# A change to a kernel

A Trainium2 kernel in raw Bass. Each change is traced through the code before it is run; then its result is given, and at the end why.

## The inputs

From the reference program:

~~~python
kernel_name = 'mk_decoder_preln_d4_seqx_r8_9bbc5f'
~~~

The reference program's inputs, by name, type and shape:

~~~text
x: float32 [8, 128, 128]
ctx_2048: float32 [8, 120, 256]
mask_BxS2_if0: int32 [8, 120]
mask_BxS2_ik0: int32 [8, 120]
L0_attn_W_Q: float32 [128, 128]
L0_attn_W_K: float32 [128, 128]
L0_attn_W_V: float32 [128, 128]
L0_attn_W_O: float32 [128, 128]
L0_xattn_W_in: float32 [128, 128]
L0_xattn_b_in: float32 [128]
L0_xattn_g_res: float32 [128]
L0_xattn_g_init: float32 [256]
L0_ffn_gate_w: float32 [128, 8]
L0_ffn_gate_b: float32 [8]
L0_ffn_w1: float32 [8, 128, 512]
L0_ffn_b1: float32 [8, 512]
L0_ffn_w2: float32 [8, 512, 128]
L0_ffn_b2: float32 [8, 128]
L1_attn_ln1_g: float32 [128]
L1_attn_ln1_b: float32 [128]
L1_attn_ln2_g: float32 [128]
L1_attn_ln2_b: float32 [128]
L1_attn_W1: float32 [128, 512]
L1_attn_b1: float32 [512]
L1_attn_W2: float32 [512, 128]
L1_attn_b2: float32 [128]
L1_xattn_b: float32 [1]
L1_ffn_router_w: float32 [8, 128]
L1_ffn_router_b: float32 [8]
L1_ffn_lang_w: float32 [4, 128]
L1_ffn_lang_b: float32 [4]
L1_ffn_w1: float32 [8, 128, 512]
L1_ffn_b1: float32 [8, 512]
L1_ffn_w2: float32 [8, 512, 128]
L1_ffn_b2: float32 [8, 128]
L2_attn_W_in: float32 [128, 512]
L2_attn_conv_w: float32 [4, 256, 256]
L2_attn_conv_b: float32 [256]
L2_attn_W_x: float32 [256, 96]
L2_attn_W_dt: float32 [64, 256]
L2_attn_b_dt: float32 [256]
L2_attn_A_log: float32 [256, 16]
L2_attn_D: float32 [256]
L2_attn_W_out: float32 [256, 128]
L2_xattn_Wq: float32 [128, 1024]
L2_xattn_Wkv: float32 [256, 2048]
L2_xattn_null_kv: float32 [2, 64]
L2_xattn_Wout: float32 [1024, 128]
L2_xattn_ln_scale: float32 [128]
L2_xattn_ln_bias: float32 [128]
L2_ffn_shared_w1: float32 [256, 128]
L2_ffn_shared_w2: float32 [128, 256]
L2_ffn_expert_w1: float32 [8, 256, 128]
L2_ffn_expert_w2: float32 [8, 128, 256]
L2_ffn_router_w: float32 [8, 128]
L2_ffn_ln_gamma: float32 [128]
L2_ffn_ln_beta: float32 [128]
L3_attn_w_qkv: float32 [128, 384]
L3_attn_w_out: float32 [128, 128]
L3_xattn_W_in: float32 [128, 128]
L3_xattn_b_in: float32 [128]
L3_xattn_g_res: float32 [128]
L3_xattn_g_init: float32 [256]
L3_ffn_Wg: float32 [128, 8]
L3_ffn_bg: float32 [8]
L3_ffn_W1: float32 [8, 128, 512]
L3_ffn_b1: float32 [8, 512]
L3_ffn_W2: float32 [8, 512, 128]
L3_ffn_b2: float32 [8, 128]
~~~

## The kernel

This version passes the check below. Parts that the changes do not touch are left out, as marked.

~~~python
from contextlib import ExitStack
import numpy as np
import concourse.bass as bass
from concourse import mybir
F32 = mybir.dt.float32
F32R = mybir.dt.float32r
BF16 = mybir.dt.bfloat16
I32 = mybir.dt.int32
U16 = mybir.dt.uint16
ACT = mybir.ActivationFunctionType
ALU = mybir.AluOpType
AX = mybir.AxisListType
P = 128
B, S, D = 8, 128, 128
TOK = B * S
M, CTX = 120, 256
# ... lines 17 to 19 left out
NEG = -1e30
# ... lines 21 to 27 left out
        self.sem, self.total = sem, 0
    def take(self, count):
        base = self.total
        self.total += count
        return Share(self.sem, base)
class Share:
    def __init__(self, sem, base):
        self.sem, self.base = sem, base
    def upto(self, n):
        return self.sem, n + self.base
class Chain:
    def __init__(self, eng, sem):
        self.eng, self.sem, self.base, self.n = eng, sem, 0, 0
        self.i, self.per = None, 0
    def step(self, ins):
        ins.then_inc(self.sem, 1)
        self.n += 1
# ... lines 45 to 50 left out
    def link(self, ins):
        self.step(ins)
        self.settle()
# ... lines 54 to 58 left out
def strided(flat, n, step, width):
    return bass.AP(tensor=flat.tensor, offset=flat.offset, ap=[flat.ap[0], [step, n], [1, width]])
# ... lines 61 to 65 left out
class Norm:
# ... lines 67 to 71 left out
    def variance(self, dve, h):
        k, q = self.k, slice(4 * h, 4 * h + 4)
        k.dchain.settle()
# ... lines 75 to 79 left out
    def normal(self, dve, h, bs=None):
        k = self.k
        dve.wait_ge(*self.rstd_ready.upto(h + 1))
        for b in bs or range(4 * h, 4 * h + 4):
            dve.tensor_scalar(k.xn[:, b, :], self.src[:, b, :], k.mv[:, b, 0:1], k.rstd[:, b:b + 1],
                              ALU.subtract, ALU.mult).then_inc(self.xn_ready.sem, 1)
# ... lines 86 to 100 left out
def token_stats(k, dve, src, bs):
    for b in bs:
        k.dchain.step(dve.bn_stats(k.bn[:, b, :], src[:, b, :]))
    k.dchain.settle()
    for b in bs:
        k.dchain.step(dve.bn_aggr(k.mv[:, b, :], k.bn[:, b, :]))
# ... lines 107 to 132 left out
class Attention:
    STEPS = 2 * B
    def __init__(self, k, norm, turn, kind, setup=None, behind=None, mixture=None):
        self.k, self.norm, self.turn, self.kind = k, norm, turn, kind
        self.setup, self.behind, self.mixture = setup, behind, mixture
# ... lines 138 to 170 left out
    def tensor(self, pe, tail=None):
        k = self.k
        if self.kind == "rope":
            self.project(pe)
            k.arrived(pe, "masks")
# ... lines 176 to 245 left out
        at = slice(h * HALF, (h + 1) * HALF)
# ... lines 247 to 256 left out
    def scores(self, pe, s):
# ... lines 258 to 271 left out
        for o in out if mask else ():
            if self.kind == "context":
                pe.matmul(o, k.three, bcast(k.key16[:, b * M:(b + 1) * M], 1, self.per), start=True, stop=False)
# ... lines 275 to 340 left out
    def first_parts(self, dve):
# ... lines 342 to 348 left out
        self.query_key_parts(dve, k.dchain, 0)
        self.key_blocks(dve, 0)
    def vector(self, dve, after, tail=None):
        k, c = self.k, self.k.dchain
        if self.kind == "rope":
            self.keys(dve, 0)
# ... lines 355 to 357 left out
            self.keys(dve, 1)
# ... lines 359 to 406 left out
    def keys(self, dve, h):
        k = self.k
        four = lambda v: v.rearrange("p (b t) -> p b t", t=S)
        for j in range(2):
# ... lines 411 to 413 left out
            k.dchain.step(dve.tensor_tensor(four(k.terms[h][:, q]), four(k.ps[:, 4 * h + 2 * j, :]),
# ... lines 415 to 417 left out
    def rotated(self, eng, c, h):
# ... lines 419 to 421 left out
        for j, dst in enumerate((k.q_all, k.k_all)):
            c.step(eng.tensor_tensor(dst[:, h * HALF:(h + 1) * HALF], k.terms[h][:, 2 * j * HALF:(2 * j + 1) * HALF],
# ... lines 424 to 446 left out
    def outputs_normal(self, dve, b):
        k, c = self.k, self.k.dchain
# ... lines 449 to 466 left out
    def pool(self, pool, after, first, then=None):
        k, c = self.k, self.k.pchain
# ... lines 469 to 535 left out
    def parts(self, eng, c, b, v, n, high, low):
        c.link(eng.tensor_copy(high[:, 0:n], v[:, b * n:(b + 1) * n]))
        c.link(eng.tensor_tensor(low[:, 0:n], v[:, b * n:(b + 1) * n], high[:, 0:n].bitcast(F32), ALU.subtract))
# ... lines 539 to 610 left out
class Experts:
# ... lines 612 to 673 left out
    def sync(self, sp, w1, w2, before=()):
# ... lines 675 to 705 left out
    def spread_gate(self, sp, n):
# ... lines 707 to 712 left out
        row = k.gate_rows[self.kind][e, 4 * h:4 * h + 4, :].rearrange("t s -> (t s)")
        sp.dma_start(k.gate_wide[i % 4], bcast(row, 0, P)).then_inc(self.gate_in[i % 4].sem, 16)
# ... lines 715 to 770 left out
    def biases(self, pe):
        k = self.k
        pe.wait_ge(*self.wT_ready.upto(1))
        k.arrived(pe, "b2")
# ... lines 775 to 845 left out
        at = self.order[n][1] * HALF + j * P
# ... lines 847 to 903 left out
    def split_x(self, dve, h):
        dve.wait_ge(*self.turn.xT_ready.upto(h + 1))
        self.split(dve, self.k.dchain, self.k.xnT, self.x_high, self.x_low, h * HALF).then_inc(self.x_split.sem, 1)
    def vector(self, dve, after=None, done=None, last=None):
        k, c = self.k, self.k.dchain
# ... lines 909 to 955 left out
    def lows(self, dve, n):
        k, i = self.k, self.place(n)
        before = [m for m in range(n) if self.crosses(m)]
        for c in (0, 2):
# ... lines 960 to 962 left out
            dve.tensor_tensor(k.h_low[(2 * i + c // 2) % 3], self.hT[n % 2][:, c:c + 2, :],
                              k.h_high[n % 2][:, c:c + 2, :].bitcast(F32), ALU.subtract).then_inc(self.low_ready.sem, 1)
    def split_w2(self, dve, chain, e):
# ... lines 966 to 968 left out
        dve.tensor_tensor(k.w2_low[p], k.w2[p], k.w2_high[p].bitcast(F32), ALU.subtract).then_inc(self.w2_split[p].sem, 1)
    def add_across(self, dve, n):
        k, c = self.k, self.k.dchain
# ... lines 972 to 980 left out
        if not first:
            ins = dve.tensor_tensor(total, total, k.gated, ALU.add)
# ... lines 983 to 986 left out
    def fold(self, dve, h):
        k = self.k
        dve.wait_ge(*self.sum_turned.upto(h + 1))
        k.dchain.link(dve.tensor_tensor(k.x[:, 4 * h:4 * h + 4, :], k.x[:, 4 * h:4 * h + 4, :],
                                        k.ps[:, 6 + h, :].rearrange("s (b d) -> s b d", d=D), ALU.add))
    def split(self, eng, chain, v, high, low, at):
        cols = slice(at, at + HALF)
        chain.link(eng.tensor_copy(high[:, cols], v[:, cols]))
        return eng.tensor_tensor(low[:, cols], v[:, cols], high[:, cols].bitcast(F32), ALU.subtract)
    def first_weights(self, pool):
        for e in (0, 1) if self.routed else (1,):
            self.split_w1(pool, self.k.pchain, e)
# ... lines 999 to 1002 left out
    def add(self, dve, n, acc):
# ... lines 1004 to 1008 left out
        if self.kind == "dense":
            ins = dve.tensor_tensor(acc[:, 4 * h:4 * h + 4, :], bcast(k.dense_b2, 1, 4),
                                    k.ps[:, 4 + n % 2, :].rearrange("s (b d) -> s b d", d=D), ALU.add)
        elif e == "shared":
            ins = dve.tensor_tensor(acc[:, 4 * h:4 * h + 4, :], acc[:, 4 * h:4 * h + 4, :],
                                    k.ps[:, 4 + n % 2, :].rearrange("s (b d) -> s b d", d=D), ALU.add)
        else:
            for j in range(4):
# ... lines 1017 to 1020 left out
                ins = dve.scalar_tensor_tensor(acc[:, t, :], k.ps[:, self.bank(n, j), j * P:(j + 1) * P],
# ... lines 1022 to 1026 left out
    def route(self, dve):
        k, c = self.k, self.k.dchain
# ... lines 1029 to 1043 left out
        if self.kind == "gelu":
# ... lines 1045 to 1047 left out
            dve.tensor_tensor(G4, G4, bcast(k.peak[:, :], 2, 4), ALU.subtract).then_inc(self.l_ready.sem, 1)
# ... lines 1049 to 1057 left out
        c.link(dve.tensor_tensor(L, L, bcast(k.peak[:, :], 2, 8), ALU.subtract))
        c.link(dve.tensor_scalar(L, L, -104.0, None, ALU.max))
        mine, other = bcast(L, 3, 8), bcast(L, 2, 8)
        c.step(dve.tensor_tensor(k.more[:, :, :, :], other, mine, ALU.is_gt))
# ... lines 1062 to 1078 left out
    def bit_ranks(self, dve, h):
        k, c, q = self.k, self.k.dchain, slice(4 * h, 4 * h + 4)
        L, peak, more, same = k.logit[:, q, :], k.peak[:, q], k.more[:, q, :, :], k.same[:, q, :, :]
# ... lines 1082 to 1085 left out
        c.link(dve.tensor_tensor(L, L, bcast(peak, 2, 8), ALU.subtract))
        c.link(dve.tensor_scalar(L, L, -104.0, None, ALU.max))
        mine, other = bcast(L, 3, 8), bcast(L, 2, 8)
        c.step(dve.tensor_tensor(more, other, mine, ALU.is_gt))
# ... lines 1090 to 1093 left out
    def bit_gates(self, dve, h):
        k, c, q = self.k, self.k.dchain, slice(4 * h, 4 * h + 4)
# ... lines 1096 to 1102 left out
class Depool:
    def __init__(self, k, norm, turn, w_inT, setup=None):
        self.k, self.norm, self.turn, self.w_inT, self.setup = k, norm, turn, w_inT, setup
        self.banks = (2, 3) if setup else (1, PT0 + 1)
        self.y_done = k.sig["dp_y_done"].take(2)
    def tensor_pooled(self, pe, h):
        k = self.k
        if self.setup:
            k.arrived(pe, "wide")
# ... lines 1112 to 1124 left out
    def add(self, dve, h):
        k = self.k
        dve.wait_ge(*self.y_done.upto(h + 1))
        k.dchain.link(dve.tensor_tensor(k.x[:, 4 * h:4 * h + 4, :], k.x[:, 4 * h:4 * h + 4, :],
                                        k.ps[:, self.banks[h], :].rearrange("s (b d) -> s b d", d=D), ALU.add))
class AfterNorm:
# ... lines 1131 to 1143 left out
    def variance(self, dve, h):
        k, q = self.k, slice(4 * h, 4 * h + 4)
        k.dchain.settle()
        dve.tensor_scalar(k.var_eps[:, q], k.mv[:, q, 1], self.eps, None, ALU.add).then_inc(self.var_ready.sem, 1)
    def centre(self, dve, h, bs=None):
        k = self.k
        for b in bs or range(4 * h, 4 * h + 4):
            k.dchain.step(dve.scalar_tensor_tensor(k.xn[:, b, :], k.r[:, b, :], k.mv[:, b, 0:1], self.gain,
                                                   ALU.subtract, ALU.mult))
# ... lines 1153 to 1155 left out
    def add_of(self, dve, h, bs):
        k, c = self.k, self.k.dchain
# ... lines 1158 to 1160 left out
        for b in bs:
            c.step(dve.scalar_tensor_tensor(k.x[:, b, :], k.xn[:, b, :], k.rstd[:, b:b + 1], k.x[:, b, :], ALU.mult, ALU.add))
        c.settle()
        token_stats(k, dve, k.x, bs)
class Mamba:
# ... lines 1166 to 1217 left out
    def tensor(self, pe, beside):
        k = self.k
        k.arrived(pe, "mamba")
# ... lines 1221 to 1268 left out
    def tensor_win(self, pe):
        k = self.k
        k.arrived(pe, "mamba")
# ... lines 1272 to 1309 left out
    def pad_rest(self, dve, h):
        k, t = self.k, self.turn
        at = (slice(None), slice(4 * h, 4 * h + 4), slice(self.K - 1, self.K - 1 + P))
        dve.wait_ge(*t.xT_ready.upto(h + 1))
        dve.tensor_tensor(k.pad_low[at], k.ps[:, t.banks[h], :].rearrange("p (b t) -> p b t", t=P),
                          k.pad_high[at].bitcast(F32), ALU.subtract).then_inc(self.low_ready.sem, 1)
    def pool_split(self, pool, ffn):
# ... lines 1317 to 1321 left out
        k.arrived(pool, "mamba")
        k.pchain.link(pool.tensor_copy(k.taps_high, taps))
        pool.wait_ge(*ffn.o_done.upto(ffn.items - 1))
        pool.tensor_tensor(k.taps_low, taps, k.taps_high.bitcast(F32), ALU.subtract).then_inc(self.weights_split.sem, 1)
        k.pchain.link(pool.tensor_copy(k.win_high, win))
        pool.tensor_tensor(k.win_low, win, k.win_high.bitcast(F32), ALU.subtract).then_inc(self.weights_split.sem, 1)
# ... lines 1328 to 1345 left out
    def spread_rows(self, pe, s, bank):
        k = self.k
        for h in range(2):
            m = pe.matmul(k.ps[:, bank + h, :], self.row(s % self.N), k.bc_full[:, h * HALF:(h + 1) * HALF], start=True, stop=True)
        m.then_inc(self.b_done.sem, 1)
    def row(self, j):
        return self.k.fold[:, j:j + 1].to_broadcast([P, P])
    def spread_c(self, pe, s):
# ... lines 1354 to 1356 left out
        at = self.N + s % self.N
        for h in range(2):
            m = pe.matmul(k.ps[:, 2 + h, :], self.row(at), k.bc_full[:, h * HALF:(h + 1) * HALF], start=True, stop=True)
# ... lines 1360 to 1424 left out
    def scalar_rates(self, act):
        k = self.k
        k.arrived(act, "mamba")
# ... lines 1428 to 1448 left out
        at = slice(h * HALF, (h + 1) * HALF)
# ... lines 1450 to 1464 left out
    def vector(self, dve, after, beside):
        k, c_ = self.k, self.k.dchain
        dve.wait_ge(*self.a_exp.upto(1))
        c_.step(dve.tensor_scalar(k.a_neg[:, :], k.a_exp[:, :, :].rearrange("p c n -> p (c n)"), -1.0, None, ALU.mult))
# ... lines 1469 to 1502 left out
    def rest_of(self, dve, h):
        k = self.k
        at = slice(h * HALF, (h + 1) * HALF)
        dve.wait_ge(*self.bc_rounded.upto(h + 1))
        dve.tensor_tensor(k.bc_low[:, at], k.ps[96:128, 4 + h, :], k.bc_low[:, at].bitcast(F32), ALU.subtract)\
            .then_inc(self.bc_ready.sem, 1)
    def driven(self, dve, c, h):
        k, at = self.k, slice(h * HALF, (h + 1) * HALF)
# ... lines 1511 to 1518 left out
    def gated(self, dve):
        k, c_ = self.k, self.k.dchain
# ... lines 1521 to 1532 left out
    def pool(self, pool):
        k = self.k
        same = k.ident[:, 0:B * (self.K - 1)].rearrange("p (b t) -> p b t", b=B)
        for v in (k.pad_high, k.pad_low):
            t = pool.tensor_tensor(v[:, :, 0:self.K - 1], same, same, ALU.subtract)
# ... lines 1538 to 1543 left out
        for s in range(self.steps):
# ... lines 1545 to 1556 left out
            if s == self.N + 1:
                pool.wait_ge(*self.y_read.upto(2))
                v = k.yg[:, 0, :].rearrange("p (b t) -> p b t", t=S)
                k.pchain.step(pool.tensor_tensor(v, v, bcast(k.s_last[:, 0, :], 2, S), ALU.add))
            if s == self.N + 3:
                pool.wait_ge(*self.gate_ready.upto(4))
                k.pchain.settle()
# ... lines 1564 to 1569 left out
class WideCross:
# ... lines 1571 to 1604 left out
    def pool(self, pool, norm, after):
        k = self.k
        pool.wait_ge(*self.turn.xT_ready.upto(2))
        k.arrived(pool, "null_k")
# ... lines 1609 to 1618 left out
    def tensor(self, pe, turn, ffn):
# ... lines 1620 to 1627 left out
        for s in range(-2, self.STEPS + 2):
# ... lines 1629 to 1650 left out
            if s == 1:
                k.arrived(pe, "null_v")
# ... lines 1653 to 1671 left out
    def first_keys(self, pe, c):
        if c == 0:
            self.k.arrived(pe, "wide_cross")
# ... lines 1675 to 1761 left out
    def vector(self, dve, norm, after, ffn):
        k = self.k
        self.queries_in(dve, 0)
        for s in range(-2, self.STEPS + 2):
# ... lines 1766 to 1775 left out
            if s >= 4 and s % 2 == 0:
# ... lines 1777 to 1779 left out
                k.dchain.settle()
# ... lines 1781 to 1798 left out
    def split_context(self, dve):
        k, c = self.k, self.k.dchain
        c.link(dve.tensor_copy(k.ctxT_high, k.ctxT))
        c.step(dve.tensor_tensor(k.ctxT_low, k.ctxT, k.ctxT_high.bitcast(F32), ALU.subtract))
        k.arrived(dve, "wide_cross")
        for high, w in ((k.wide_k_high, slice(0, TOK)), (k.wide_v_high, slice(TOK, 2 * TOK))):
            c.link(dve.tensor_copy(high, k.wkv[:, :, w]))
            dve.tensor_tensor(k.wkv_low[:, :, w], k.wkv[:, :, w], high.bitcast(F32), ALU.subtract).then_inc(self.split.sem, 1)
# ... lines 1807 to 1818 left out
    def scaled(self, dve, s):
        k, c = self.k, self.k.dchain
# ... lines 1821 to 1895 left out
COL = {name: sum(n for _, n in ROWS[:j]) for j, (name, _) in enumerate(ROWS)}
NROWS = sum(n for _, n in ROWS)
WIDE = ["ln1_g", "ln1_b", "ln2_g", "ln2_b", "dense_b2", "b_in0", "b_in3", "g_init0", "g_init3", "ln_scale", "ln_bias"]
LOADS = {"x": 1, "x_late": 1, "first": 1, "l0": 6, "lens": 1, "rows": len(ROWS), "routers": 3, "gates": 3, "pool_consts": 1,
         "masks": 1, "ctx": 1, "keys": 6, "wide": len(WIDE) + 4, "b2": 24, "bit": 11, "l3": 2, "mamba": 6, "null_k": 2,
         "wide_cross": 3, "null_v": 1}
def constants():
    f = np.float32
    theta = (f(1.0) / f(10000.0) ** (np.arange(0, 8, 2, dtype=f) / f(8))).astype(f)
    angle = np.outer(np.arange(S, dtype=f), theta).astype(f)
# ... lines 1906 to 1916 left out
    causal = np.where(off >= 0, 0.0, NEG)
    band = np.where(np.abs(off) <= 32, 0.0, NEG)
    half = np.concatenate([np.eye(P), causal, band], axis=1)
    return early.astype(f), late.astype(f), (half.astype(f).view(np.uint32) >> 16).astype(np.uint16)
class Setup:
    def __init__(self, k):
# ... lines 1923 to 1949 left out
        self.keyrow = t("keyrow", 1)
    def tensor_first(self, pe):
        k = self.k
        k.arrived(pe, "first")
        spin(k, pe, 5, 7)
        k.arrived(pe, "l0")
# ... lines 1956 to 1977 left out
    def vector_first(self, dve):
        k, c = self.k, self.k.dchain
        dve.wait_ge(*self.w_ready.upto(1))
        for j in range(2):
            src = k.wT[:, j, :].rearrange("p (h j) -> p h j", j=8)
            dst = k.w_flip[:, j, :].rearrange("p (h j) -> p h j", j=8)
            c.step(dve.tensor_scalar(dst[:, :, 0:4], src[:, :, 4:8], -1.0, None, ALU.mult))
            t = dve.tensor_copy(dst[:, :, 4:8], src[:, :, 0:4])
            c.step(t) if j == 0 else t.then_inc(self.flipped.sem, 1)
        k.arrived(dve, "lens")
# ... lines 1988 to 1992 left out
    def vector_context(self, dve, part):
        k, c = self.k, self.k.dchain
        if part < 2:
            k.arrived(dve, "ctx")
            for b in range(4 * part, 4 * part + 4):
                c.step(dve.bn_stats(k.bn[0:M, b, :], k.ctx[0:M, b * CTX:(b + 1) * CTX]))
            return
        c.settle()
        for b in range(B):
            c.step(dve.bn_aggr(k.ctx_mv[0:M, b, :], k.bn[0:M, b, :]))
# ... lines 2003 to 2006 left out
    def tensor_rows(self, pe):
        k = self.k
        k.arrived(pe, "rows")
        pe.transpose(k.ps[:, 6, 0:NROWS], k.rows[0:NROWS, :], k.ident[0:NROWS, 0:NROWS]).then_inc(self.small_turned.sem, 1)
        k.arrived(pe, "routers")
# ... lines 2012 to 2017 left out
    def vector_edges(self, dve):
        k = self.k
        k.arrived(dve, "pool_consts")
# ... lines 2021 to 2036 left out
    def tensor_plug(self, pe):
        k = self.k
        k.arrived(pe, "pool_consts")
        pe.wait_ge(*self.edge_ready.upto(1))
        pe.matmul(k.ps[:, 7, 0:B], k.upto_here, k.edge[:, :], start=True, stop=True).then_inc(self.plug_done.sem, 1)
    def vector_plug(self, dve):
        k, c = self.k, self.k.dchain
# ... lines 2044 to 2052 left out
    def pool_counts(self, pool):
        k, c = self.k, self.k.pchain
# ... lines 2055 to 2068 left out
        for b in range(B):
            t = pe.transpose(k.ps[0:M, 2 + b // 4, b % 4 * P:(b % 4 + 1) * P], k.pick[:, b, :], k.ident)
            if b % 4 == 3:
                t.then_inc(self.pick_turned.sem, 1)
    def tensor_raw(self, pe):
        k = self.k
        pe.wait_ge(*self.pickT_ready.upto(2))
        pe.wait_ge(*self.patches_ready.upto(2))
        for b in range(B):
            m = pe.matmul(k.ps[:, b // 4, b % 4 * P:(b % 4 + 1) * P], k.pickT[0:M, b * P:(b + 1) * P],
                          k.patches[0:M, b * D:(b + 1) * D], start=b % 4 == 0, stop=True, skip_group_check=True)
            if b % 4 == 3:
                m.then_inc(self.pooled_done.sem, 1)
    def tensor_context(self, pe, h):
        k = self.k
        if h == 0:
            k.arrived(pe, "ctx")
            pe.wait_ge(*self.raw_ready.upto(2))
        for b in range(4 * h, 4 * h + 4):
            for c in range(2):
                j = 2 * b + c
                if j >= 8 and j % 4 == 0:
                    pe.wait_ge(*self.ctxT_ready.upto(j // 4 - 1))
                t = pe.transpose(k.ps[:, j // 4 % 2, j % 4 * P:j % 4 * P + M],
                                 k.ctx[0:M, b * CTX + c * P:b * CTX + (c + 1) * P], k.ident[0:M, 0:M])
                if j % 4 == 3:
                    t.then_inc(self.ctx_turned.sem, 1)
    def scalar_spread(self, act, h):
        k = self.k
        act.wait_ge(*self.spread_done.upto(h + 1))
        act.activation(k.patches[0:M, h * HALF:(h + 1) * HALF], k.ps[0:M, h, :], ACT.Copy)\
            .then_inc(self.patches_ready.sem, 1)
    def scalar_pick(self, act):
        k = self.k
        for h in range(2):
            act.wait_ge(*self.pick_turned.upto(h + 1))
            act.activation(k.pickT[0:M, h * HALF:(h + 1) * HALF], k.ps[0:M, 2 + h, :], ACT.Copy)\
                .then_inc(self.pickT_ready.sem, 1)
    def scalar_raw(self, act):
        k = self.k
        for h in range(2):
            act.wait_ge(*self.pooled_done.upto(h + 1))
            act.activation(k.pooled_raw[:, 4 * h:4 * h + 4, :].rearrange("p b d -> p (b d)"), k.ps[:, h, :], ACT.Copy)\
                .then_inc(self.raw_ready.sem, 1)
    def scalar_context(self, act, h):
        k = self.k
        for j in range(2 * h, 2 * h + 2):
            act.wait_ge(*self.ctx_turned.upto(j + 1))
            src = k.ps[:, j % 2, :].rearrange("p (b c t) -> p c b t", b=2, c=2)[:, :, :, 0:M]
            dst = k.ctxT[:, :, 2 * j * M:2 * (j + 1) * M].rearrange("p c (b t) -> p c b t", t=M)
            for c in range(2):
                t = act.activation(dst[:, c], src[:, c], ACT.Copy)
            t.then_inc(self.ctxT_ready.sem, 1)
    def vector_scaled(self, dve, h):
        k, q = self.k, slice(4 * h, 4 * h + 4)
        k.arrived(dve, "wide")
        dve.wait_ge(*self.raw_ready.upto(h + 1))
        dve.wait_ge(*self.spread_done.upto(2))
        dve.tensor_tensor(k.r[:, q, :], k.pooled_raw[:, q, :], bcast(k.wide["g_init0"], 1, 4), ALU.mult)\
            .then_inc(self.raw_used.sem, 1)
    def vector_pooled(self, dve, h):
        k, q = self.k, slice(4 * h, 4 * h + 4)
        dve.wait_ge(*self.raw_used.upto(h + 1))
        k.dchain.link(dve.tensor_tensor(k.x[:, q, :], k.x[:, q, :], k.r[:, q, :], ALU.add))
    def pool_pooled(self, pool):
        k = self.k
        pool.wait_ge(*self.raw_used.upto(2))
        k.arrived(pool, "wide")
# ... lines 2137 to 2161 stand in the diff
        t = lambda name, n: k.sig["bw_" + name].take(n)
        self.scale_ready = t("scale_ready", 1)
        self.rounded = t("rounded", 1)
        self.turned = t("turned", 9)
        self.in_sbuf = t("in_sbuf", 9)
    def vector(self, dve):
        k, c = self.k, self.k.dchain
        k.arrived(dve, "bit")
        for j, (raw, n, width) in enumerate(((k.bit_raw1, 18, P), (k.bit_raw2, 9, 2 * P))):
            sc = k.bit_scale[:, 18 * j:18 * j + n]
            c.link(dve.tensor_reduce(sc, raw[:, :, :], AX.X, ALU.add, apply_absolute_value=True))
            c.link(dve.tensor_scalar(sc, sc, 1.0 / width, 1e-5, ALU.mult, ALU.max))
        c.step(dve.tensor_scalar(k.bit_half[:, :], k.bit_scale[:, :], 0.5, None, ALU.mult))
        dve.tensor_scalar(k.bit_mhalf[:, :], k.bit_scale[:, :], -0.5, None, ALU.mult).then_inc(self.scale_ready.sem, 1)
    def pool(self, pool):
        k, c = self.k, self.k.pchain
        pool.wait_ge(*self.scale_ready.upto(1))
        for j, (raw, n, width) in enumerate(((k.bit_raw1, 18, P), (k.bit_raw2, 9, 2 * P))):
            for t in range(n):
                q = slice(18 * j + t, 18 * j + t + 1)
                scale, times = (k.bit_scale[:, q], ALU.mult) if j else (1.0, ALU.mult)
                c.step(pool.tensor_scalar(k.bit_up[:, 0:width], raw[:, t, :], k.bit_half[:, q], scale, ALU.is_gt, times))
                c.link(pool.tensor_scalar(k.bit_down[:, 0:width], raw[:, t, :], k.bit_mhalf[:, q], scale, ALU.is_lt, times))
                last = pool.tensor_tensor(raw[:, t, :], k.bit_up[:, 0:width], k.bit_down[:, 0:width], ALU.subtract)
                if j == 1 and t == n - 1:
                    last.then_inc(self.rounded.sem, 1)
                else:
                    c.link(last)
    def tensor(self, pe):
        k = self.k
        pe.wait_ge(*self.rounded.upto(1))
        for e in range(9):
            if e >= 2:
                pe.wait_ge(*self.in_sbuf.upto(e - 1))
            for c in range(2):
                pe.transpose(k.ps[:, e % 2, c * P:(c + 1) * P], k.bit_raw1[:, 2 * e + c, :], k.ident)
            for c in range(2):
                t = pe.transpose(k.ps[:, e % 2, (2 + c) * P:(3 + c) * P], k.bit_raw2[:, e, c * P:(c + 1) * P], k.ident)
            t.then_inc(self.turned.sem, 1)
    def scalar(self, act):
        k = self.k
        for e in range(9):
            act.wait_ge(*self.turned.upto(e + 1))
            act.activation(k.bit_w1T[:, e * 256:(e + 1) * 256], k.ps[:, e % 2, 0:256], ACT.Copy)
            act.activation(k.bit_w2T[:, e * 256:(e + 1) * 256], k.ps[:, e % 2, 256:512], ACT.Copy)\
                .then_inc(self.in_sbuf.sem, 1)
class Arena:
    def __init__(self, tensor):
        self.tensor, self.at, self.most = tensor, 0, 0
    def take(self, *shape, dtype=F32):
        n = int(np.prod(shape))
        words = n if dtype == F32 else (n + 1) // 2
        v = self.tensor[:, self.at:self.at + words]
        if dtype == BF16:
            v = v.bitcast(BF16)
        self.at += (words + 7) // 8 * 8
        self.most = max(self.most, self.at)
        assert self.at <= self.tensor.shape[1], (self.at, self.tensor.shape)
        if len(shape) == 2:
            v = v.rearrange("p (a b) -> p a b", a=shape[0])
        elif len(shape) == 3:
            v = v.rearrange("p (a b c) -> p a b c", a=shape[0], b=shape[1])
        return v
    def rewind(self, at):
        self.at = at
class Kit:
    def arrived(self, eng, group):
        eng.wait_ge(self.loads[group], 16 * LOADS[group])
# ... lines 2230 to 2249 left out
def decoder(nc, a, out):
    ctx = ExitStack()
    with ctx:
# ... lines 2253 to 2260 left out
        k.gate_rows = {n: nc.dram_tensor(n + "_gate_rows", (8, B, S), F32).ap() for n in ("relu", "gelu", "gate")}
# ... lines 2262 to 2269 left out
        with nc.sbuf_tensor("work", [P, WORK_WORDS], F32) as plain:
# ... lines 2271 to 2278 left out
        halves = keep.take(3 * P, dtype=BF16)
# ... lines 2280 to 2286 left out
        k.one16 = keep.take(2, dtype=BF16)
# ... lines 2288 to 2291 left out
        wide = keep.take(len(WIDE), D)
        k.wide = {n: wide[:, j, :] for j, n in enumerate(WIDE)}
        k.ln1_g, k.ln1_b, k.dense_b2 = k.wide["ln1_g"], k.wide["ln1_b"], k.wide["dense_b2"]
        bias = keep.take(36)
        k.router_b = {"relu": bias[:, 0:8], "gelu": bias[:, 8:16], "gate": bias[:, 16:24], "bit": bias[:, 28:36]}
        k.lang_b = bias[:, 24:28]
        k.wT = keep.take(6, P)
        k.l0_wvT, k.l0_woT = k.wT[:, 2, :], k.wT[:, 3, :]
        l3_qkv, k.l3_wo = keep.take(3 * D), keep.take(D)
        k.l3_qk, k.l3_wv = [l3_qkv[:, 0:D], l3_qkv[:, D:2 * D]], l3_qkv[:, 2 * D:3 * D]
        blocks = shared.take(3, TOK)
        k.wide_v_high = shared_rounded.take(2, TOK)
        shared_rounded.take(TOK)
        k.b2_blocks = {n: blocks[0:64, j, :] for j, n in enumerate(("relu", "gelu", "gate"))}
        k.ctx, k.ctxT = shared.take(B * CTX), shared.take(2, B * M)
        k.ctxT_high = shared_rounded.take(2, B * M)
        shared_rounded.take(B * CTX - 2 * B * M)
        k.ctxT_low = shared_rounded.take(2, B * M)
        k.pooled_raw = keep.take(B, D)
        k.key_row, k.key_b, k.null_k = keep.take(B * M), keep.take(1), keep.take(1)
        k.bit_w2T = keep.take(9 * 256)
        k.mb_win, k.mb_conv, k.mb_wx, k.wx_all = keep.take(4 * P), keep.take(8, 2 * P), keep.take(2, 96), keep.take(2, P)
        k.mb_wdt, k.mb_wout = keep.take(2 * P)[0:64, :], keep.take(2, D)
        k.a_log, k.a_exp, k.a_neg, k.s_last = keep.take(2, 16), keep.take(2, 16), keep.take(32), keep.take(2, B)
        k.w, k.logit, k.lang, k.lp = keep.take(64), keep.take(B, 8), keep.take(B, 4), keep.take(B, 5)
        k.peak = keep.take(B)
        k.w1 = [keep.take(HALF) for _ in range(2)]
        k.w2 = [keep.take(4, D) for _ in range(2)]
        k.bit_scale, k.bit_half, k.bit_mhalf = (keep.take(27) for _ in range(3))
        at = shared.at
        assert at == shared_rounded.at
        k.bit_raw1, k.bit_raw2 = shared.take(18, P), shared.take(9, 2 * P)
        beyond = shared.take(2, HALF)
        shared.rewind(at)
        k.wq, k.wkv, k.wout = shared.take(8 * P), shared.take(2, 2048), shared.take(8, D)
        shared_rounded.take(8 * P)
        k.wkv_low = shared_rounded.take(2, 2048)
        k.gate_wide = [beyond[:, 0, :], beyond[:, 1, :], blocks[:, 0, 0:HALF], blocks[:, 0, HALF:TOK]]
        rounded = Arena(ctx.enter_context(nc.sbuf_tensor("rounded", [P, ROUNDED_WORDS], F32R)))
        k.bit_w1T, parts = rounded.take(9 * 256), rounded.take(4 * HALF)
        k.fold = rounded.take(32)
        at = rounded.at
        k.w2_high, k.w2_low = ([rounded.take(4, D) for _ in range(2)] for _ in range(2))
        rounded.rewind(at)
        k.wide_k_high = rounded.take(2, TOK)
        k.bc_full, k.bc, k.bc_low = parts[:, 0:TOK], parts[64:128, 0:TOK], parts[96:128, 0:TOK]
        rounded.rewind(0)
        k.q_high, k.q_low = ([rounded.take(P) for _ in range(2)] for _ in range(2))
        k.kb_high, k.kb_low = ([rounded.take(4, P) for _ in range(2)] for _ in range(2))
        k.k_high, k.k_low = (rounded.take(P) for _ in range(2))
        k.w1_high, k.w1_low = ([parts[:, (2 * j + p) * HALF:(2 * j + p + 1) * HALF] for p in range(2)] for j in range(2))
        k.x_parts, k.bit_x_parts = ([v[:, j * TOK:(j + 1) * TOK] for j in range(2)] for v in (k.bit_w1T, parts))
        k.p = [work.take(16, P) for _ in range(2)]
        k.pT4 = [work.take(4, P) for _ in range(2)]
        k.pair = [k.p[0][:, 0:8, :], k.p[0][:, 8:16, :]]
        k.mx, k.nmx = ([work.take(16) for _ in range(2)] for _ in range(2))
        k.total, k.rec = ([work.take(16) for _ in range(2)] for _ in range(2))
        at = work.at
        k.terms = [v.rearrange("p h t -> p (h t)") for v in k.p]
        k.q_all, k.k_all, k.v_tok = work.take(TOK), work.take(TOK), work.take(B, D)
        k.oT, k.o_tok, k.o_aug = work.take(P), work.take(P), work.take(2 * P)
        late = work.take(3 * P)
        k.upto_here, k.iota, k.filter = (late[:, j * P:(j + 1) * P] for j in range(3))
        k.idxT, k.edge, k.plug = work.take(B), work.take(B), work.take(B)
        k.ctx_mv, k.ctx_ms = work.take(B, 2), work.take(B)
        k.w_raw = k.terms[0][:, TOK:TOK + 6 * P].rearrange("p (a b) -> p a b", a=6)
        k.rows, k.router_rows = k.pT4[1][:, 0, :], k.pT4[1][:, 1, :]
        k.w_flip = k.pT4[0][:, 0:2, :]
        k.l0_qk = [k.wT[:, 0, :], k.w_flip[:, 0, :], k.wT[:, 1, :], k.w_flip[:, 1, :]]
# ... lines 2361 to 2368 stand in the diff
        k.pooled3 = k.pooled_raw
        after_attention = work.at
        k.v_block = [work.take(16, 32) for _ in range(2)]
# ... lines 2372 to 2377 stand in the diff
        work_rounded.rewind(work.at)
        k.h_high = [work_rounded.take(4, HALF) for _ in range(2)]
        k.h_low = [work_rounded.take(2, HALF) for _ in range(3)]
        assert work_rounded.at <= after_attention, (work_rounded.at, after_attention)
        k.gated = k.xnT[:, HALF:TOK]
        k.sum_wide = k.r[:, :, :].rearrange("p b d -> p (b d)")
        work.rewind(at)
        k.qT, k.woT = work.take(8, P), work.take(8, P)
        k.wpT = [work.take(8, P) for _ in range(2)]
        work.rewind(0)
        work.take(2, TOK)
        runs_at = work.at
        work.rewind(0)
        k.gate, k.u = work.take(2, TOK), work.take(2, TOK)
        k.delta, k.du, k_sC = work.take(2, TOK), work.take(2, TOK), work.take(2, TOK)
        at = work.at
        aside = work.take(2, TOK)
        k.aside = [aside[:, j, :] for j in range(2)]
        s2 = work.take(2, TOK)
        work.rewind(at)
        k.wv = work.take(16 * 64)
        runs = [work.take(7, 4 * (M + 1))]
        work.rewind(2 * TOK)
        k.bit_hT = [work.take(2, HALF) for _ in range(2)]
        work.rewind(runs_at)
        runs += [work.take(6, 4 * (M + 1)), k.mb_conv.rearrange("p n o -> p (n o)")[:, 0:3 * 4 * (M + 1)].rearrange("p (n t) -> p n t", n=3)]
        k.kT_runs = [v.rearrange("p n (b t) -> p (n b) t", b=4) for v in runs]
        k.kT = [v[:, j, :].rearrange("p (b t) -> p b t", b=4) for v, n in ((runs[1], 6), (runs[2], 3), (runs[0], 7)) for j in range(n)]
        work.rewind(at)
        work_rounded.rewind(at)
        k.pad_high, k.pad_low = work_rounded.take(8, 131), work_rounded.take(8, 131)
        work_rounded.rewind(8 * TOK)
        k.taps_low, k.win_high, k.win_low = work_rounded.take(4, 2 * P), work_rounded.take(2 * P), work_rounded.take(2 * P)
        k.taps_high = parts[:, TOK:2 * TOK].rearrange("p (n o) -> p n o", n=4)
        k.dA = [k.u[:, c, :].rearrange("p (b t) -> p b t", t=S) for c in range(2)]
        k.yg = k.du
        k.s, k.sC = [s2[:, c, :] for c in range(2)], [k_sC[:, c, :] for c in range(2)]
        k.dlT = s2[0:64, 1, :]
        k.cb = [k.xnT, k.r[:, :, :].rearrange("p b d -> p (b d)")]
        k.mb_taps = k.mb_conv.rearrange("p n o -> p (n o)")[:, 0:4 * 2 * P].rearrange("p (n o) -> p n o", n=4)
        k.mb_winT = k.p[0][:, 0:2, :]
        k.s_lasts = k.w1[0][:, 0:2 * 16 * B].rearrange("p (c n b) -> p c n b", c=2, b=B)
        k.wT_small = k.wT_route[0:64, :]
        col = lambda name: k.cols[:, COL[name]:COL[name] + 1]
        setup = Setup(k)
        bits = BitWeights(k)
        n0 = Norm(k)
        t0 = Turn(k, n0)
        l0_attn = Attention(k, n0, t0, "rope", setup)
        n1 = Norm(k, again=True)
        t1 = Turn(k, n1, scale=col("g_res0"))
        l0_cross = Depool(k, n1, t1, k.wT[:, 4, :], setup)
        n2 = Norm(k)
        t2 = Turn(k, n2)
        l0_ffn = Experts(k, n2, t2, "relu")
        n3 = Norm(k)
        t3 = Turn(k, n3, (OB, MB))
        l1_attn = Attention(k, n3, t3, "self", mixture=l0_ffn)
        n4 = Norm(k, src=k.r)
        t4 = Turn(k, n4, (0, PT0 + 1), scale=col("ln1_g"), bias=col("ln1_b"))
        l1_dense = Experts(k, n4, t4, "dense")
        l1_after = AfterNorm(k, k.wide["ln2_g"], k.wide["ln2_b"])
        n6 = Norm(k)
        t6 = Turn(k, n6, (OB, MB), scale=1.0 / np.sqrt(16.0))
        l1_cross = Attention(k, n6, t6, "context")
        n7 = Norm(k)
        t7 = Turn(k, n7, (0, PT0 + 1))
        l1_ffn = Experts(k, n7, t7, "gelu")
        n8 = Norm(k)
# ... lines 2447 to 2466 left out
        def _(sp):
# ... lines 2468 to 2483 left out
            row = lambda name, v, n: load("rows", k.rows[COL[name]:COL[name] + n, :], v)
            for name, v in (("relu_b1", "L0_ffn_b1"), ("gelu_b1", "L1_ffn_b1"), ("gate_b1", "L3_ffn_b1")):
                row(name, a[v].rearrange("e (c p) -> (e c) p", p=P), 32)
            for name, v, n in (("dense_b1", "L1_attn_b1", 4), ("g_res0", "L0_xattn_g_res", 1),
# ... lines 2488 to 2491 left out
                row(name, a[v].rearrange("(c p) -> c p", p=P), n)
# ... lines 2493 to 2507 left out
            for j in range(3):
                load("keys", k.key_mask[32 * j:32 * j + 1, :], a["mask_BxS2_ik0"].rearrange("b s -> (b s)").unsqueeze(0))
                load("keys", k.key_b[32 * j:32 * j + 1, :], a["L1_xattn_b"].unsqueeze(0))
# ... lines 2511 to 2568 left out
            if j == -2:
                t13.tensor_half(pe, 0)
            if j == 0:
                l3_cross.tensor_pooled(pe, 0)
                l3_cross.tensor_half(pe, 0)
            if j == 3:
                t14.tensor_half(pe, 0)
        def depool_copies(act, j):
            if j == -1:
                t13.scalar_half(act, 0)
            if j == 3:
                t14.scalar_half(act, 0)
        def depool_sums(dve, j):
            if j == 1:
                l3_cross.add(dve, 0)
                token_stats(k, dve, k.x, range(4))
                n14.variance(dve, 0)
            if j == 3:
                n14.normal(dve, 0)
        def depool_second(pe, n):
            if n == -1:
                t13.tensor_half(pe, 1)
            if n == 0:
                l3_cross.tensor_pooled(pe, 1)
                l3_cross.tensor_half(pe, 1)
        def packed_first(pe, n):
            if n == 15:
                t12.tensor_half(pe, 0)
            if n == 16:
                k.arrived(pe, "l3")
                l3_attn.project_half(pe, 0)
        def packed_copies(act, n):
            if n == 16:
                t12.scalar_half(act, 0)
            if n == 17:
                l3_attn.queries(act, 0)
                l3_attn.values(act, 0)
        @block.tensor
        def _(pe):
            pe.wait_ge(preset, PRESETS)
            setup.tensor_first(pe)
            t0.tensor_half(pe, 0)
            l0_attn.tensor(pe, tail=pooled_first)
            setup.tensor_context(pe, 0)
            t1.tensor_half(pe, 1)
            l0_cross.tensor_half(pe, 1)
            setup.tensor_context(pe, 1)
            t2.tensor_half(pe, 0)
            k.arrived(pe, "gates")
            spin(k, pe, OB, 10)
            l0_ffn.tensor(pe, tail=lambda pe: t3.tensor_half(pe, 0))
            l1_attn.tensor(pe, tail=lambda pe, j: t4.tensor_half(pe, 0) if j == -1 else None)
            spin(k, pe, 1, 2)
            l2_mamba.tensor_win(pe)
            l1_dense.tensor(pe, beside=lambda pe, n: pe.wait_ge(*l2_mamba.winT_ready.upto(1)) if n < 0 else None)
            pe.wait_ge(*setup.keyrow.upto(1))
            t6.tensor_half(pe, 0)
            l2_mamba.tensor_taps(pe)
            l1_cross.tensor(pe, tail=lambda pe, j: t7.tensor_half(pe, 0) if j == -1 else None)
            spin(k, pe, 1, 3)
            l1_ffn.tensor(pe, tail=lambda pe: t8.tensor_half(pe, 0))
            bits.tensor(pe)
            t8.tensor_half(pe, 1)
            pe.wait_ge(*bits.in_sbuf.upto(9))
            l2_mamba.tensor(pe, l2_cross)
            l2_cross.tensor(pe, t11, l2_ffn)
            l2_ffn.tensor(pe, beside=packed_first)
            l3_attn.tensor(pe, tail=depool_first)
# ... lines 2637 to 2646 stand in the diff
            for h in range(2):
                if h:
                    n6.normal(dve, 0)
                l1_dense.add(dve, h, k.r)
                dve.wait_ge(*l1_dense.acc_done.upto(h + 1))
                token_stats(k, dve, k.r, range(4 * h, 4 * h + 4))
                l1_after.variance(dve, h)
                if h:
                    l1_cross.first_parts(dve)
                l1_after.centre(dve, h)
                if h:
                    l1_cross.maxima(dve, 0)
                l1_after.add(dve, h, n6)
        @block.vector
        def _(dve):
            k.dchain = Chain(dve, chains[0])
            dve.wait_ge(preset, PRESETS)
            for h in range(2):
                k.arrived(dve, "x_late" if h else "x")
                token_stats(k, dve, k.x, range(4 * h, 4 * h + 4))
                n0.variance(dve, h)
            n0.normal(dve, 0)
            setup.vector_first(dve)
            n0.normal(dve, 1)
            l0_attn.vector(dve, n1)
            n1.normal(dve, 1)
            setup.vector_scaled(dve, 0)
            l0_cross.add(dve, 0)
            setup.vector_pooled(dve, 0)
            token_stats(k, dve, k.x, range(4))
            n2.variance(dve, 0)
            setup.vector_scaled(dve, 1)
            l0_cross.add(dve, 1)
            n2.normal(dve, 0)
            setup.vector_pooled(dve, 1)
            l0_ffn.split_x(dve, 0)
            token_stats(k, dve, k.x, range(4, 8))
            n2.variance(dve, 1)
            k.arrived(dve, "gates")
            l0_ffn.vector_start(dve, split_first=False)
            bits.vector(dve)
            l0_ffn.vector(dve, n3, done=beside_relu, last=lambda dve: l1_attn.maxima(dve, 0))
            l1_attn.vector(dve, n4, tail=lambda dve, j: l1_dense.split_x(dve, 0) if j == 0 else None)
            l1_dense.vector_start(dve, split_first=False)
            dense_sums(dve)
            l1_cross.vector(dve, n7, tail=lambda dve, j: l1_ffn.split_x(dve, 0) if j == 0 else None)
            l1_ffn.vector_start(dve, split_first=False)
            l1_ffn.vector(dve, n8)
            l2_mamba.pad_rest(dve, 0)
            n8.normal(dve, 1)
            l2_mamba.pad_rest(dve, 1)
            l2_mamba.vector(dve, n9, l2_cross)
            for h in range(2):
                n9.normal(dve, h)
            l2_cross.vector(dve, l2_after, n11, l2_ffn)
            l2_after.add(dve, 1, n11)
            l2_ffn.vector_start(dve, split_first=False)
            l2_ffn.vector(dve, n12, done=lambda dve, n: l3_attn.first_parts(dve) if n == 15 else None,
                          last=lambda dve: l3_attn.maxima(dve, 0))
            l3_attn.vector(dve, n13, tail=depool_sums)
            l3_ffn.split_x(dve, 0)
            n13.normal(dve, 1)
            l3_cross.add(dve, 1)
            token_stats(k, dve, k.x, range(4, 8))
            n14.variance(dve, 1)
            l3_ffn.vector_start(dve, split_first=False)
            l3_ffn.vector(dve)
        @block.scalar
        def _(act):
            k.achain = Chain(act, chains[1])
            act.wait_ge(preset, PRESETS)
            act.activation(k.peak[:, 0:1], k.one_col, ACT.Copy)
            setup.scalar_first(act)
            t0.scalar_half(act, 0)
            l0_attn.scalar(act, tail=pooled_copies)
            setup.scalar_raw(act)
            setup.scalar_context(act, 0)
            t1.scalar_half(act, 1)
            setup.scalar_context(act, 1)
            t2.scalar_half(act, 0)
            l0_ffn.scalar(act)
            t3.scalar_half(act, 0)
            l1_attn.scalar(act, tail=lambda act, j: t4.scalar_half(act, 0) if j < 0 else None)
            l2_mamba.scalar_win(act)
            l1_dense.scalar(act)
            t6.scalar_half(act, 0)
            l2_mamba.scalar_taps(act)
            l1_cross.scalar(act, tail=lambda act, j: t7.scalar_half(act, 0) if j < 0 else None)
            l1_ffn.scalar(act, l2_mamba.scalar_rates)
            t8.scalar_half(act, 0)
            bits.scalar(act)
            t8.scalar_half(act, 1)
            l2_mamba.scalar(act)
            l2_cross.scalar_first(act)
            l2_cross.scalar(act, t11)
            l2_ffn.scalar(act, beside=packed_copies)
            l3_attn.scalar(act, tail=depool_copies)
            l3_ffn.scalar(act, beside=lambda act, n: t13.scalar_half(act, 1) if n == 0 else None)
        @block.gpsimd
        def _(pool):
            k.pchain = Chain(pool, chains[2])
            for v, value in ((k.minus_half, -0.5), (k.ones, 1.0), (k.one16, 1.0), (k.key_row, 0.0), (k.key_b, 0.0), (bias[:, 28:36], 0.0),
                             (k.lp[:, :, 4], 0.0), (blocks[0:64, :, :], 0.0)):
                pool.memset(v, value).then_inc(preset, 1)
            pool.wait_ge(preset, PRESETS)
# ... lines 2752 to 2757 stand in the diff
            l1_attn.pool(pool, n4, l1_dense, l1_after.pool_bias)
            l1_after.power(pool, 0)
            n6.power(pool, 0)
            l1_after.power(pool, 1)
            l1_cross.pool(pool, n7, l1_ffn)
            n8.power(pool, 0)
            l2_mamba.pool_split(pool, l1_ffn)
            n8.power(pool, 1)
            l2_mamba.pool(pool)
            n9.pool(pool)
            l2_cross.pool(pool, l2_after, n11)
            l2_after.power(pool, 1)
            n11.power(pool, 1)
            n12.power(pool, 0)
            l3_attn.pool(pool, n13, l3_ffn, lambda pool: n14.power(pool, 0))
            n14.power(pool, 1)
def kernel(**inputs):
    import concourse.bacc as _bacc
    from concourse.bass_utils import run_bass_kernel_spmd as _run
    arrays = {f"in_{name}_dram": np.ascontiguousarray(v) for name, v in inputs.items()}
    arrays.update({f"in_{name}_dram": v for name, v in zip(("early", "late", "halves"), constants())})
    nc = _bacc.Bacc("TRN2", target_bir_lowering=False, num_devices=1)
    args = {}
    for name, v in arrays.items():
        args[name[3:-5]] = nc.dram_tensor(name, v.shape, mybir.dt.from_np(v.dtype), kind="ExternalInput").ap()
    out = nc.dram_tensor("out_0_dram", (B, S, D), F32, kind="ExternalOutput").ap()
    decoder(nc, args, out)
    return _run(nc, [arrays], core_ids=[0]).results[0]["out_0_dram"]
~~~

## The check

Each version is built for the chip and then run in the instruction-level simulator with its race detector on. The run must end, and the outputs must be finite and agree with the reference within bounds. A version can fail by a data race, a semaphore race, a deadlock, NaN or inf, wrong values, a read of memory that it has not written, or a refusal by the build. The simulator fills memory that was never written with NaN and refuses most reads of bytes that still belong to an earlier tile.

## Change 1, to the kernel above

~~~diff
--- before.py
+++ after.py
@@ -2137,25 +2137,23 @@
         k.pchain.link(pool.tensor_tensor(k.pooled3[:, :, :], k.pooled_raw[:, :, :], bcast(k.wide["g_init3"], 1, B), ALU.mult))
         pool.tensor_tensor(k.pooled3[:, :, :], k.pooled3[:, :, :], bcast(k.wide["b_in3"], 1, B), ALU.add)\
             .then_inc(k.pooled_ready.sem, 1)
-    def vector_mask(self, dve):
-        k, c = self.k, self.k.dchain
-        k.arrived(dve, "keys")
+    def pool_mask(self, pool):
+        k, c = self.k, self.k.pchain
+        k.arrived(pool, "keys")
         row = k.key_row[0:96, :]
-        c.link(dve.memset(k.three, 0.0))
+        c.link(pool.memset(k.three, 0.0))
         for j in range(3):
-            c.step(dve.memset(k.three[32 * j:32 * j + 1, :], 1.0))
-        c.link(dve.tensor_copy(row, k.key_mask))
-        c.link(dve.tensor_scalar(row, row, -1.0, -NEG, ALU.add, ALU.mult))
-        c.link(dve.tensor_scalar(row, row, k.key_b[0:96, 0:1], None, ALU.add))
-    def vector_mask_parts(self, dve):
-        k, c = self.k, self.k.dchain
-        row = k.key_row[0:96, :]
-        c.link(dve.tensor_copy(k.key16, row))
-        c.link(dve.tensor_tensor(row, row, k.key16, ALU.subtract))
-        c.step(dve.tensor_copy(k.key16[32:64, :], row[32:64, :]))
-        c.link(dve.tensor_copy(k.key16[64:96, :], row[64:96, :]))
-        c.link(dve.tensor_tensor(row[64:96, :], row[64:96, :], k.key16[64:96, :], ALU.subtract))
-        dve.tensor_copy(k.key16[64:96, :], row[64:96, :]).then_inc(self.keyrow.sem, 1)
+            c.link(pool.memset(k.three[32 * j:32 * j + 1, :], 1.0))
+        c.link(pool.tensor_copy(row, k.key_mask))
+        c.link(pool.tensor_scalar(row, row, -1.0, -NEG, ALU.add, ALU.mult))
+        c.link(pool.tensor_scalar(row, row, k.key_b[0:96, 0:1], None, ALU.add))
+        c.link(pool.tensor_copy(k.key16, row))
+        c.link(pool.tensor_tensor(row, row, k.key16, ALU.subtract))
+        c.step(pool.tensor_copy(k.key16[32:64, :], row[32:64, :]))
+        c.link(pool.tensor_copy(k.key16[64:96, :], row[64:96, :]))
+        c.link(pool.tensor_tensor(row[64:96, :], row[64:96, :], k.key16[64:96, :], ALU.subtract))
+        pool.tensor_copy(k.key16[64:96, :], row[64:96, :]).then_inc(self.keyrow.sem, 1)
+        pool.wait_ge(*self.keyrow.upto(1))
 class BitWeights:
     def __init__(self, k):
         self.k = k
@@ -2361,8 +2359,6 @@
         k.edges = k.r.rearrange("p b d -> p (b d)")[:, 0:4 * P].bitcast(BF16).rearrange("p (b t) -> p b t", b=B)
         k.lens, k.cum, k.idx, lens = (k.k_all[0:B, j * M:(j + 1) * M] for j in range(4))
         k.lens_i, k.key_mask = lens.bitcast(I32), k.key_row[0:96, :].bitcast(I32)
-        k.key16 = k.pT4[0].rearrange("p a b -> p (a b)").bitcast(BF16)[0:96, 0:B * M]
-        k.three = k.pT4[1][:, 2, 0:P // 2].bitcast(BF16)[0:96, :]
         k.pick = k.pooled_raw.rearrange("p b t -> p (b t)")[:, 0:B * M].rearrange("p (b t) -> p b t", b=B)
         k.ctx_n = k.r
         k.pickT, k.patches = k.terms[1][:, 0:TOK], k.terms[1][:, TOK:2 * TOK]
@@ -2372,6 +2368,7 @@
         k.pT = [work.take(8, P) for _ in range(2)]
         work.rewind(after_attention)
         k.hT = [work.take(4, HALF) for _ in range(2)]
+        k.key16, k.three = work.take(B * M, dtype=BF16)[0:96, :], work.take(P, dtype=BF16)[0:96, :]
         work.rewind(0)
         k.more, k.same, k.rank, k.wT_route = work.take(B, 8, 8), work.take(B, 8, 8), work.take(B, 8), work.take(P)
         k.bit_up, k.bit_down = work.take(2 * P), work.take(2 * P)
@@ -2637,10 +2634,6 @@
             spin(k, pe, 2, 6)
             l3_ffn.tensor(pe, beside=depool_second)
         def beside_relu(dve, n):
-            if n == 11:
-                setup.vector_mask(dve)
-            if n == 12:
-                setup.vector_mask_parts(dve)
             if n == 14:
                 l1_attn.first_parts(dve)
         def dense_sums(dve):
@@ -2752,6 +2745,7 @@
             n0.pool(pool)
             l0_attn.pool(pool, n1, l0_ffn)
             n2.pool(pool)
+            setup.pool_mask(pool)
             bits.pool(pool)
             setup.pool_pooled(pool)
             n3.power(pool, 0)
~~~

### Trace

1. The diff, in order.
 - `vector_mask` and `vector_mask_parts` (DVE, `dchain`) become one `pool_mask` (GpSimd, `pchain`). It touches `three`, `key_row`/`key_mask`, `key_b`, `key16` and `keyrow`. The three one-row memsets go from `step` to `link`, and a final wait on `keyrow` is added.
 - The views `k.key16` on `pT4[0]` and `k.three` on `pT4[1]` are removed.
 - Both names are taken from `work` after `k.hT`, before `work.rewind(0)`.
 - `beside_relu` loses its calls at n == 11 and n == 12.
 - `setup.pool_mask(pool)` is inserted between `n2.pool(pool)` and `bits.pool(pool)`.

2. Where do the new buffers lie? HALF is 512 words, from `parts = take(4 * HALF)` sliced as two TOK halves.
 - `p` takes 2 x 2048, so 0..4096. `pT4` takes 2 x 512, to 5120. `mx`, `nmx`, `total`, `rec` take 8 x 16, to 5248.
 - `q_all`, `k_all`, `v_tok` take 3072, to 8320. `oT`, `o_tok`, `o_aug` take 512, to 8832. `late` takes 384, to 9216. `idxT`, `edge`, `plug` take 24, and `ctx_mv`, `ctx_ms` take 24, to 9264 = `after_attention`.
 - `v_block` takes 2 x 512, to 10288, and `pT` takes 2 x 1024, to 12336.
 - After the rewind to 9264, `hT` takes 2 x 2048, to 13360. `key16` is 960 bf16 = 480 words, 13360..13840. `three` is 128 bf16 = 64 words, 13840..13904.

3. Does it fit? The passing code takes `at` = 10240, `wv` 1024 and then `runs` 7 x 484 = 3388, ending at 14652 under the same assertion. 13904 lies below that, so the arena does not grow. The views have shapes [96, 960] and [96, 128], as before.

4. Does a following allocation move? `work.rewind(0)` comes next, so `more` starts at 0 either way. `work_rounded.rewind(work.at)` still gets 512+512+64+128+512 = 1728. `h_high` reaches 5824 and `h_low` 8896, within the assertion of 9264.

5. Is 13360..13904 used by anything else between the pool's write and the reads in `l1_cross`?
 - Attention kinds use `v_block`/`pT`, up to 12336. `hT` stops at 13360. `qT`, `woT`, `wpT` run 5248..9344.
 - Mamba work started early: `mb_winT` is in `p[0]`, `taps_low`/`win_*` run 8192..9728, and the pads run 10240..12336.
 - Overlapping names are `s2` (12288..14336, with `dlT` from 13312) and `runs[0]` (11264..14652). These belong to `l2_mamba` and `l2_cross`. `tensor_win`, `tensor_taps`, `scalar_win`, `scalar_taps` and `scalar_rates` run earlier, and their printed destinations are not `s2`; their bodies are partly left out.
 No printed overlap exists in the window.

6. Is the later overwrite ordered after the PE reads of `key16`? `s`, `dlT` and the runs are filled in `l2_mamba`/`l2_cross`, after `l1_ffn`, whose PE work follows all `l1_cross` matmuls. The Trainium skill's TensorE page states that matmuls start and complete in program order, so any wait on a later matmul covers the reads. For example, `pad_rest` waits on `xT_ready` of the turn after `l1_ffn`. The exact lines filling `s2` are left out.

7. Who wrote the region before? Layer 0 attention stops at 12336, and `hT` of `l0_ffn` at 13360. No earlier writer or reader is printed, so the early pool write meets none.

8. The chain by hand.
 - `link(memset(three, 0.0))` settles. Three one-row memsets at partitions 0, 32 and 64 are each linked.
 - `link(tensor_copy(row, key_mask))` converts int32 to float on the same bytes, element for element. `(m - 1) * 1e30` follows, then the `key_b` add, each linked.
 - `key16 = bf16(row)`, linked. `row -= key16`, linked.
 - `step` copies rows 32..63. The next instruction copies rows 64..95, which is disjoint. Its `link` settles both counts, the semaphore being shared by the chain.
 - `row[64:96] -= key16[64:96]`, linked. The last copy writes `key16[64:96]` after that read has completed, and increments `keyrow`.
 The skill's GPSIMD page warns that consecutive Pool instructions are no barrier between cores. Here every dependent pair has a settle between, and operands keep their partitions anyway.

9. Does one increment of `keyrow` on the final copy cover `three` and the other `key16` rows? All earlier writes were settled on the pool before that copy was issued. PE has `pe.wait_ge(*setup.keyrow.upto(1))` before `t6` and `l1_cross.tensor`. This closes the read side. The pool's own final wait needs 1, and its own copy supplies it.

10. Are the operands legal on GpSimd? All are in SBUF. Memset of bf16 already occurs with `one16`, and `bits.pool` uses `tensor_scalar` with a [P, 1] pointer. The new forms include the int32 to float copy, the float to bf16 copy, and a subtract with one float and one bf16 input. The skill says the ordinary elementwise path computes in fp32; the exact integer add needs all-integer operands, so it does not apply. The mask values 0 and 1 convert exactly. The skill does not name a ban on mixed input dtypes here.

11. Are unwritten bytes read? `three` is zeroed over 96 rows and 128 columns. `key16` is written over 96 x 960. `key_row` and `key_b` are preset to 0.0 on the pool. The loads fill rows 0, 32 and 64, and `k.arrived(pool, "keys")` waits for 16 x 6 = 96. Unloaded rows stay finite, and meet zero rows of `three`.

12. Can the earlier `keys` wait close a cycle? The pool now blocks before `bits.pool`, `pool_pooled` and `n3.power`. The six loads target `key_row` and `key_b` and are issued by SP after the row loads. Any SP wait in lines 2493 to 2507 is left out. A cycle would need SP to wait there on `rounded`, `pooled_ready` or `n3`, and nothing printed shows that.

13. What went with the removed DVE calls? The `keys` wait and several `dchain` settles. DVE has no other printed reader of `key_row`, `key16` or `three`. `first_parts` at n == 14 reads the l1 query data; its guard lines are left out. In `rope` use, `dchain` order is independent of n == 11. `pT4` merely loses an occupant.

14. Weighing: no printed line yields a fault. The riskiest new access is the write of `key16` at words 13360..13840. It is closed below by `hT` ending at 13360, and on the read side by PE's `keyrow` wait. Remaining doubt concerns unprinted early users of `s2`, the SP order and the mixed-dtype subtract. The forecast is a pass.

Verdict before the run: it passes the check (chance of passing: 85 in 100).

### Result

The version passed the check. It also gave the right result on a Trainium2 chip.

## Why change 1 passed

A near version failed with a data race:

~~~text
RaceCondition: Serialization hazard (Pool instruction with Q7 core 0 reading SBUF partitions 64-79 then Pool instruction with Q7 core 4 reading SBUF partitions 64-79): the earlier instruction is Pool instruction #112 and engine Pool is only synchronized with Pool instructions through #111 when the current instruction issues; two Q7 cores both reading, or both writing, the same 16 SBUF partitions at the same time can corrupt data and hang the Pool engine (seen on trn2 hardware). Make the Pool engine wait for the earlier instruction's completion before it issues the current one.
Earlier instruction:
[cut]
~~~

From that version to this one:

~~~diff
--- before.py
+++ after.py
@@ -2154,4 +2154,5 @@
         c.link(pool.tensor_tensor(row[64:96, :], row[64:96, :], k.key16[64:96, :], ALU.subtract))
         pool.tensor_copy(k.key16[64:96, :], row[64:96, :]).then_inc(self.keyrow.sem, 1)
+        pool.wait_ge(*self.keyrow.upto(1))
 class BitWeights:
     def __init__(self, k):
~~~

The riskiest place is the seam between `pool_mask` and `bits.pool`. The last mask instruction is `pool.tensor_copy(k.key16[64:96, :], row[64:96, :])`. Q7 cores are counted from an operand's start partition (settled fact), so core 0 reads partitions 64-79 there.

`bits.pool` follows on the same queue. Its first compute instruction reads `raw[:, t, :]` from partition 0, so core 4 reads 64-79. Its `pool.wait_ge(*self.scale_ready.upto(1))` awaits a DVE increment that says nothing about the pool's copy. The added `pool.wait_ge(*self.keyrow.upto(1))` makes Pool wait for that copy first.

The near version lacks only this line. Its message names core 0, then core 4, reading partitions 64-79, with Pool synchronized only through #111 and not #112. It does not print the two operations; #112 is likely the last copy, and the later one likely the first `tensor_scalar` of `bits.pool`. The rule comes from the message. It applies even though the two instructions share no data.

Inside `pool_mask`, `link` separates each change of start partition that moves a core onto another's partitions. The one `c.step` copy, on 32-63, precedes a copy on 64-95, so no partition is shared. The last linked one-row memset likewise separates core 0's write at partition 64 from core 4's in the full-row copy.

The trace in hindsight. The forecast was right, but the trace missed the risk that the near version exposes. One clause is false as an argument, the last one of step 8. The space sums recount: `hT` ends at 13360, `key16` at 13840, `three` at 13904, below 14652.

Step 8 tested only dependent pairs and relied on "operands keep their partitions anyway". Keeping partitions does not fix which core serves them when start partitions differ: in the zeroing of `three` core 4 writes partition 64, and in the one-row memset there core 0 does, so the settles are needed. Step 9 noted the pool's final wait only as satisfiable ("its own copy supplies it"), not as what separates the copy from `bits.pool`.

The result settles the doubts left open in steps 10 and 12: the mixed-dtype subtract builds and gives right values, and SP order closes no cycle. It also shows no race reported on the region of steps 5 and 6. Steps 5, 6, 12 and 13 rested partly on left-out lines.

To carry over. When work moves to GpSimd, compare each pair of neighbouring Pool instructions whose operands start at different partitions, including the next block's first one, and look for a completion wait between them even where they share no data.
